# A change to a kernel

A Trainium2 kernel in raw Bass. Each change is traced through the code before it is run; then its result is given, and at the end why.

## The inputs

From the reference program:

~~~python
kernel_name = 'mk_adaln_ffn_d1_seqx_r4_70ee34'
~~~

The reference program's inputs, by name, type and shape:

~~~text
x: float32 [64, 64, 512]
itok_B_0_7: int32 [64]
fside_8xS_0: float32 [8, 64]
L0_cond_weights: float32 [8, 64, 64]
L0_ffn_gate_weight: float32 [16, 512]
L0_ffn_expert_bias: float32 [16]
L0_ffn_gate_proj: float32 [16, 256, 512]
L0_ffn_up_proj: float32 [16, 256, 512]
L0_ffn_down_proj: float32 [16, 512, 256]
L0_ffn_shared_gate: float32 [256, 512]
L0_ffn_shared_up: float32 [256, 512]
L0_ffn_shared_down: float32 [512, 256]
~~~

## The kernel

This version passes the check below.

~~~python
from contextlib import ExitStack
import concourse.bass as bass
from concourse import mybir
F32 = mybir.dt.float32
F32R = mybir.dt.float32r
I32 = mybir.dt.int32
U32 = mybir.dt.uint32
ALU = mybir.AluOpType
ACT = mybir.ActivationFunctionType
AX = mybir.AxisListType
P = 128
B, C, H = 64, 64, 512
N = B * C
NT = N // P
E, TOPK = 16, 4
NG, GS, TOPG = 4, 4, 2
SCALING = 2.5
I = 256
HK, IK = H // P, I // P
UP = HK * 2 * I
EW = UP + IK * H
SPLITS = 3
NS = 8
NR = (N * TOPK + E * (P - 1)) // P
NRP = NR + NR % 2
RING = 4
BIG = 3.0e38
class Tile:
    def __init__(self, rnd, slot):
        self.rnd, self.slot = rnd, slot
    def __add__(self, d):
        return Tile(self.rnd + (self.slot + d) // RING, (self.slot + d) % RING)
    def done(self, d=0):
        return self.rnd * RING + (self.slot + d)
def tile_at(n):
    return Tile(n // RING, n % RING)
def run_tiles(eng, first, head, rounds, tail, step):
    for n in range(first, first + head):
        step(tile_at(n), n)
    start = first + head
    with eng.Fori(0, rounds) as turn:
        for j in range(RING):
            step(Tile(turn + (start + j) // RING, (start + j) % RING), None)
    for n in range(start + RING * rounds, start + RING * rounds + tail):
        step(tile_at(n), n)
def build(nc, x, itok, fside, cond_w, gate_w, expert_bias, ffn_w, out):
    x_rows = x.rearrange("b c t -> (b c) t")
    h_rows = nc.dram_tensor("h_rows", [N + P, H + E], F32).ap()
    with ExitStack() as ctx:
        def sb(name, shape, dt=F32):
            return ctx.enter_context(nc.sbuf_tensor(name, shape, dt))
        def ps(name):
            return ctx.enter_context(nc.psum_tensor(name, [P, 512], F32))
        def sem(name):
            return ctx.enter_context(nc.semaphore(name))
        ident = sb("ident", [P, P])
        before = sb("before", [P, P])
        ones = sb("ones", [P, P])
        key16 = sb("key16", [P, E])
        iota_lane = sb("iota_lane", [P, P])
        iota_tile = sb("iota_tile", [P, NRP])
        iota_full = sb("iota_full", [P, NT])
        token1 = sb("token1", [P, NT])
        pad_row = sb("pad_row", [P, 1])
        part_no = sb("part_no", [P, 1])
        itok_row = sb("itok_row", [1, B], I32)
        itok8 = sb("itok8", [NS, B], I32)
        subj1h = sb("subj1h", [NS, B])
        fside2 = sb("fside2", [NS, 2 * C])
        bias_tok = sb("bias_tok", [P, NT])
        gate_sb = sb("gate_sb", [P, HK * E])
        ebias = sb("ebias", [P, E])
        raw_w = sb("raw_w", [P, 2 * EW])
        split_w = sb("split_w", [P, SPLITS * 2 * EW], F32R)
        cond_sb = sb("cond_sb", [P, NS * C])
        x_ring = sb("x_ring", [P, RING, H])
        cw_ring = sb("cw_ring", [P, RING, P])
        tok_ring = sb("tok_ring", [P, RING, H + E])
        aT = sb("aT", [P, 2, H])
        xT_hi = sb("xT_hi", [P, 2, H], F32R)
        xT_lo = sb("xT_lo", [P, 2, H], F32R)
        silu, hid = aT[:, :, 0:I], aT[:, :, I:2 * I]
        hidT_hi = sb("hidT_hi", [P, 2, I], F32R)
        hidT_lo = sb("hidT_lo", [P, 2, I], F32R)
        y_ring = sb("y_ring", [P, RING, H])
        zeros = y_ring[:].rearrange("p r h -> p (r h)")[:, 0:H + E]
        gidx_s = [sb(f"gidx{s}", [P, 1], U32) for s in range(RING)]
        sidx_s = [sb(f"sidx{s}", [P, 1], U32) for s in range(RING)]
        scores = sb("scores", [P, NT * E])
        passing = [raw_w[:, EW + k * NT * E:EW + (k + 1) * NT * E] for k in range(TOPK + 2)]
        assert (TOPK + 2) * NT * E <= EW
        biased, t0, chosen = passing[0], passing[1], passing[2:]
        t1 = sb("t1", [P, NT * E])
        mask = sb("mask", [P, NT * E])
        small = [aT[:, k % 2, k // 2 * NT * NG:(k // 2 + 1) * NT * NG] for k in range(6)]
        red = sb("red", [P, NT])
        red2 = sb("red2", [P, NT])
        weights_te = sb("weights_te", [P, NT, E])
        slot_f = sb("slot_f", [P, NT, TOPK])
        slot_i = sb("slot_i", [P, NT * TOPK], I32)
        part_i = sb("part_i", [P, NT * TOPK], I32)
        slot_tile = sb("slot_tile", [P, NT, TOPK])
        slot_lane = sb("slot_lane", [P, NT, TOPK])
        e0 = sb("e0", [P, E])
        e1 = sb("e1", [P, E])
        tiles_e = sb("tiles_e", [P, E])
        size_key = sb("size_key", [P, E])
        rank2 = sb("rank2", [P, E])
        used = sb("used", [P, E])
        n_used = sb("n_used", [P, 1])
        big = sb("big", [P, E])
        turn_e = sb("turn_e", [P, E])
        col_tmp = sb("col_tmp", [E, E])
        used_col, start_col, end_col, turn_col = [sb(f"expert_col{k}", [E, 1]) for k in range(4)]
        begun = sb("begun", [E, NR])
        running = sb("running", [E, NR])
        takes = sb("takes", [E, E + SPLITS + 1])
        n_tiles = sb("n_tiles", [1, 1])
        turn_f = sb("turn_f", [1, NR + 1])
        prep_f = sb("prep_f", [1, NR])
        prep_t = sb("prep_t", [1, NR])
        order = sb("order", [1, E + SPLITS + 1], I32)
        eid = sb("eid", [1, NR], I32)
        turn_i = sb("turn_i", [1, NR + 1], I32)
        woff = sb("woff", [1, NR], I32)
        need = sb("need", [1, NR], I32)
        live = sb("live", [1, E + 1], I32)
        prep_odd = sb("prep_odd", [1, NR], I32)
        prep_third = sb("prep_third", [1, NR], I32)
        opens = sb("opens", [1, NR], I32)
        prep = sb("prep", [1, NR], I32)
        lane1h = sb("lane1h", [P, 2, TOPK, P], F32R)
        entry = sb("entry", [P, 2, TOPK, NRP], F32R)
        idx_all = sb("idx_all", [P, NR], U32)
        pad_tmp = sb("pad_tmp", [P, NR])
        psT = [ps(f"psT{i}") for i in range(2)]
        psGU = [ps(f"psGU{i}") for i in range(2)]
        psY = [ps(f"psY{i}") for i in range(2)]
        psH = ps("psH")
        psM = ps("psM")
        consts = sem("consts")
        pool_step = sem("pool_step")
        small_loaded = sem("small_loaded")
        raw_loaded = sem("raw_loaded")
        shared_loaded = sem("shared_loaded")
        high_ready = sem("high_ready")
        low_a_done = sem("low_a_done")
        low_b_done = sem("low_b_done")
        x_loaded = [sem(f"x_loaded{s}") for s in range(RING)]
        x_in = [sem(f"x_in{s}") for s in range(RING)]
        cond_w_ready = sem("cond_w_ready")
        weights_ready = sem("weights_ready")
        weights_stored = sem("weights_stored")
        xhi_ready = sem("xhi_ready")
        hidhi_ready = sem("hidhi_ready")
        subj_ready = sem("subj_ready")
        bias_ps = sem("bias_ps")
        cond_done = sem("cond_done")
        h_ready = sem("h_ready")
        h_stored = [sem(f"h_stored{s}") for s in range(RING)]
        pads_stored = sem("pads_stored")
        a_xposed = sem("a_xposed")
        a_xT_ready = sem("a_xT_ready")
        logits_done = sem("logits_done")
        scored = sem("scored")
        dve = sem("dve")
        mask_ready = sem("mask_ready")
        prefix_done = sem("prefix_done")
        expert_tab = sem("expert_tab")
        turns_ready = sem("turns_ready")
        turns_summed = sem("turns_summed")
        entry_ready = sem("entry_ready")
        table_done = sem("table_done")
        slots_ready = sem("slots_ready")
        h_loaded = [sem(f"h_loaded{s}") for s in range(RING)]
        gathered = [sem(f"gathered{s}") for s in range(RING)]
        out_stored = [sem(f"out_stored{s}") for s in range(RING)]
        scattered = [sem(f"scattered{s}") for s in range(RING)]
        idx_copied = sem("idx_copied")
        pool_clear = sem("pool_clear")
        sp_clear = sem("sp_clear")
        xposed = sem("xposed")
        xT_ready = sem("xT_ready")
        gu_done = sem("gu_done")
        silu_ready = sem("silu_ready")
        hid_ready = sem("hid_ready")
        hid_xposed = sem("hid_xposed")
        hidT_ready = sem("hidT_ready")
        down_done = sem("down_done")
        y_ready = sem("y_ready")
        SMALL = 8 * 16
        COND = (0, RING, NT // RING - 1, 2)
        SHARED = (0, RING, NT // RING - 2, RING)
        TURNS = (NR - 4) // RING
        ROUTED = (NT, NR - 3 - RING * TURNS, TURNS, 3)
        LAST = NT + NR - 1
        FIRST_LOADS = [0, 2, NT - RING]
        assert FIRST_LOADS[2] >= NT - SHARED[3] and (E - len(FIRST_LOADS)) % 2
        HIGH_A, LOW_A = UP // 2, EW // 2
        def split_slot(odd, third, start=0, size=EW):
            return (raw_w[:, bass.ds(odd * EW + start, size)], split_w[:, bass.ds(third * (2 * EW) + start, size)],
                    split_w[:, bass.ds(third * (2 * EW) + (EW + start), size)])
        def rows(t, ap):
            return ap[bass.ds(t.done() * P, P), 0:H]
        block = ctx.enter_context(nc.Block())
        @block.sync
        def _(sp):
            sp.dma_start(itok_row[:], itok.unsqueeze(0)).then_inc(small_loaded, 16)
            sp.dma_start(itok8[:], itok.partition_broadcast(NS)).then_inc(small_loaded, 16)
            for half in range(2):
                sp.dma_start(fside2[:, half * C:(half + 1) * C], fside).then_inc(small_loaded, 16)
                sp.dma_start(cond_sb[half * C:(half + 1) * C, :].rearrange("c (n d) -> c n d", d=C),
                             cond_w.rearrange("n c d -> c n d")).then_inc(small_loaded, 16)
            sp.dma_start(gate_sb[:], gate_w).then_inc(small_loaded, 16)
            sp.dma_start(ebias[:], expert_bias.partition_broadcast(P)).then_inc(small_loaded, 16)
            def load_x(t, n):
                if n is None or n >= RING:
                    sp.wait_ge(cond_done, t.done(1 - RING))
                sp.dma_start(x_ring[:, t.slot, :], rows(t, x_rows)).then_inc(x_in[t.slot], 16)
            for n in range(RING):
                load_x(tile_at(n), n)
            def cond_step(t, n):
                if n is None or n + RING < NT:
                    load_x(t + RING, None if n is None else n + RING)
                elif n + RING == NT:
                    sp.dma_start(raw_w[:, 0:EW], ffn_w[E]).then_inc(shared_loaded, 16)
                sp.wait_ge(h_ready, t.done(1))
                sp.dma_start(rows(t, h_rows), tok_ring[:, t.slot, 0:H]).then_inc(h_stored[t.slot], 16)
            run_tiles(sp, 0, RING, NT // RING - 2, RING, cond_step)
            for s in range(RING):
                sp.wait_ge(h_stored[s], 16 * (NT // RING))
            def load_h(t):
                sp.dma_start(tok_ring[:, t.slot, 0:H], rows(t, h_rows)).then_inc(h_loaded[t.slot], 16)
            def load_residual(t):
                sp.dma_start(x_ring[:, t.slot, :], rows(t, x_rows)).then_inc(x_loaded[t.slot], 16)
            sp.wait_ge(cond_done, NT)
            for n in range(RING):
                load_residual(tile_at(n))
            sp.wait_ge(a_xposed, NT)
            for n in range(RING - 1):
                load_h(tile_at(n))
            def load_raw(turn, odd):
                expert = sp.value_load(order[0:1, bass.ds(turn, 1)], min_val=0, max_val=E - 1)
                sp.dma_start(raw_w[:, odd * EW:(odd + 1) * EW],
                             ffn_w[bass.ds(expert, 1), :, :].rearrange("o p w -> (o p) w")
                             ).then_inc(raw_loaded, 16)
            sp.wait_ge(expert_tab, 1)
            def shared_step(t, n):
                if n in FIRST_LOADS:
                    turn = 1 + FIRST_LOADS.index(n)
                    if turn > 1:
                        sp.wait_ge(raw_loaded, 16 * (turn - 1))
                        sp.wait_ge(low_a_done, turn - 1)
                        sp.wait_ge(low_b_done, turn - 1)
                    load_raw(turn, turn % 2)
                if n is None or n + 3 < NT:
                    if n is None or n > 0:
                        sp.wait_ge(xposed, t.done())
                    load_h(t + 3)
                sp.wait_ge(y_ready, t.done(1))
                sp.dma_start(rows(t, out), y_ring[:, t.slot, :]).then_inc(out_stored[t.slot], 16)
                if n is None or n + RING < NT:
                    load_residual(t + RING)
            run_tiles(sp, *SHARED, shared_step)
            def turn_step(turn, odd):
                with sp.If(sp.value_load(live[0:1, bass.ds(turn, 1)], min_val=0, max_val=1)):
                    sp.wait_ge(raw_loaded, (turn + -1) * 16)
                    sp.sem_inc(sp_clear, 1)
                    sp.wait_ge(low_a_done, turn + -1)
                    sp.sem_inc(sp_clear, 1)
                    sp.wait_ge(low_b_done, turn + -1)
                    sp.sem_inc(sp_clear, 1)
                    load_raw(turn, odd)
            with sp.Fori(0, (E - len(FIRST_LOADS)) // 2) as pair:
                for j in range(2):
                    turn_step(pair * 2 + (len(FIRST_LOADS) + 1 + j), j)
            turn_step(E, 0)
        @block.gpsimd
        def _(pool):
            count = [0]
            def link(ins):
                count[0] += 1
                ins.then_inc(pool_step, 1)
                pool.wait_ge(pool_step, count[0])
            link(pool.memset(cw_ring[:], 0.0))
            link(pool.memset(zeros, 0.0))
            link(pool.memset(ident[:], 0.0))
            link(pool.memset(ones[:], 1.0))
            link(pool.affine_select(out=ident[:], in_=ident[:], compare_op=ALU.not_equal, fill=1.0,
                                    base=0, pattern=[[-1, P]], channel_multiplier=1))
            link(pool.affine_select(out=before[:], in_=ones[:], compare_op=ALU.is_gt, fill=0.0,
                                    base=0, pattern=[[1, P]], channel_multiplier=-1))
            def iota(t, step, base, per_partition):
                link(pool.iota(t[:], [[step, t.shape[1]]], base=base, channel_multiplier=per_partition,
                               allow_small_or_imprecise_dtypes=True))
            iota(key16, -1, E, 0)
            iota(iota_lane, 1, 0, 0)
            iota(iota_tile, 1, 0, 0)
            iota(iota_full, P, 0, 0)
            iota(token1, P, 1, 1)
            iota(pad_row, 0, N + 1, 1)
            iota(part_no, 0, 0, 1)
            pool.sem_inc(consts, 1)
            pool.dma_start(h_rows[N:N + P, :], zeros).then_inc(pads_stored, 16)
            pool.dma_start(out[N:N + P, :], zeros[:, 0:H]).then_inc(pads_stored, 16)
            pool.wait_ge(small_loaded, SMALL)
            def cond_step(t, n):
                for half in range(2):
                    subject = pool.value_load(itok_row[0:1, bass.ds(t.done() * 2 + half, 1)],
                                              min_val=0, max_val=NS - 1)
                    if half == 0 and (n is None or n >= RING):
                        pool.wait_ge(cond_done, t.done(1 - RING))
                        pool.sem_inc(pool_clear, 1)
                    a, b = half * C, half * C + C
                    pool.tensor_copy(cw_ring[a:b, t.slot, a:b],
                                     cond_sb[a:b, bass.ds(subject * C, C)]).then_inc(cond_w_ready, 1)
            run_tiles(pool, COND[0], COND[1], COND[2], 0, cond_step)
            def split_low(odd, third, turn):
                pool.wait_ge(high_ready, turn * 2 + 2)
                for start, size, done in ((0, LOW_A, low_a_done), (LOW_A, EW - LOW_A, low_b_done)):
                    raw, high, low = split_slot(odd, third, start, size)
                    pool.tensor_tensor(low, raw, high.bitcast(F32), ALU.subtract).then_inc(done, 1)
            pool.wait_ge(cond_w_ready, 2 * NT)
            split_low(0, 0, 0)
            pool.wait_ge(weights_ready, 1)
            pool.dma_start(h_rows[0:N, H:H + E].rearrange("(c p) e -> p c e", p=P), weights_te[:]
                           ).then_inc(weights_stored, 16)
            split_low(1, 1, 1)
            split_low(0, 2, 2)
            pool.wait_ge(weights_stored, 16)
            pool.wait_ge(slots_ready, 1)
            pool.wait_ge(pads_stored, 32)
            for s in range(RING):
                pool.wait_ge(h_stored[s], 16 * (NT // RING))
                pool.wait_ge(out_stored[s], 16 * (NT // RING))
            def copy_idx(dst, t, nth):
                pool.tensor_copy(dst[:], idx_all[:, bass.ds(t.done(-NT), 1)]).then_inc(idx_copied, 1)
                pool.wait_ge(idx_copied, nth)
            def gather(t, nth):
                copy_idx(gidx_s[t.slot], t, nth)
                pool.sem_inc(pool_clear, 1)
                pool.indirect_dma_start(tok_ring[:, t.slot, :], None, h_rows[:, :],
                                        bass.IndirectOffsetOnAxis(gidx_s[t.slot][:], 0)
                                        ).then_inc(gathered[t.slot], 16)
            def scatter(t, n, nth):
                copy_idx(sidx_s[t.slot], t, nth)
                pool.wait_ge(y_ready, t.done(1))
                pool.sem_inc(pool_clear, 1)
                if n != NT:
                    with pool.If(pool.value_load(opens[0:1, bass.ds(t.done(-NT), 1)], min_val=0, max_val=1)):
                        for s in range(RING):
                            if n is None or n >= NT + RING or s < t.slot:
                                pool.wait_ge(scattered[s], (t.rnd - NT // RING + (1 if s < t.slot else 0)) * 16)
                        pool.sem_inc(pool_clear, 1)
                pool.indirect_dma_start(out[:, :], bass.IndirectOffsetOnAxis(sidx_s[t.slot][:], 0),
                                        y_ring[:, t.slot, :], None, compute_op=ALU.add
                                        ).then_inc(scattered[t.slot], 16)
            pool.wait_ge(xposed, NT)
            for n in range(3):
                gather(tile_at(NT + n), n + 1)
            def routed_step(t, n):
                r = t.done(-NT)
                if n is None or n + 3 <= LAST:
                    if n != NT:
                        pool.wait_ge(hid_ready, t.done())
                    gather(t + 3, r * 2 + (4 if n == NT else 3))
                    nth = r * 2 + 4
                else:
                    nth = 2 * (NR - 3) + 3 + (n - (LAST - 2))
                if n != NT:
                    scatter(t + -1, None if n is None else n - 1, nth)
                    next_weights(r + -1)
            def next_weights(r):
                turn = pool.value_load(prep[0:1, bass.ds(r, 1)], min_val=0, max_val=E)
                with pool.If(turn):
                    odd = pool.value_load(prep_odd[0:1, bass.ds(r, 1)], min_val=0, max_val=1)
                    third = pool.value_load(prep_third[0:1, bass.ds(r, 1)], min_val=0, max_val=SPLITS - 1)
                    raw, high, low = split_slot(odd, third, 0, LOW_A)
                    pool.wait_ge(high_ready, turn * 2 + 2)
                    pool.sem_inc(pool_clear, 1)
                    pool.tensor_tensor(low, raw, high.bitcast(F32), ALU.subtract).then_inc(low_a_done, 1)
            run_tiles(pool, *ROUTED, routed_step)
            scatter(tile_at(LAST), LAST, 2 * NR)
            for s in range(RING):
                pool.wait_ge(scattered[s], 16 * ((NR + RING - 1 - s) // RING))
        @block.scalar
        def _(act):
            def cond_step(t, n):
                if n is None or 1 <= n <= NT:
                    act.wait_ge(a_xposed, t.done())
                    if n is None or n >= 3:
                        act.wait_ge(logits_done, t.done(-2))
                    act.activation(aT[:, (t.slot + 1) % 2, :], psT[(t.slot + 1) % 2][:], ACT.Copy
                                   ).then_inc(a_xT_ready, 1)
                if n is None or n >= 2:
                    act.wait_ge(logits_done, t.done(-1))
                    act.activation(scores[:, bass.ds(t.done(-2) * E, E)], psGU[t.slot % 2][:, 0:E],
                                   ACT.Sigmoid).then_inc(scored, 1)
            run_tiles(act, *COND, cond_step)
            def copy_xT(t, n):
                act.wait_ge(xposed, t.done(1))
                if n is None or n >= 2:
                    act.wait_ge(gu_done, t.done(-1))
                act.activation(xT_hi[:, t.slot % 2, :], psT[t.slot % 2][:], ACT.Copy).then_inc(xhi_ready, 1)
            def copy_hidT(t, n):
                act.wait_ge(hid_xposed, t.done(1))
                if n is None or n >= 2:
                    act.wait_ge(down_done, t.done(-1))
                act.activation(hidT_hi[:, t.slot % 2, :], psH[:, 0:I], ACT.Copy).then_inc(hidhi_ready, 1)
            def split_high(odd, third):
                raw, high, low = split_slot(odd, third)
                act.activation(high, raw, ACT.Copy).then_inc(high_ready, 2)
            def next_weights(t, first_part):
                turn = act.value_load(prep[0:1, bass.ds(t.done(-NT), 1)], min_val=0, max_val=E)
                with act.If(turn):
                    odd = act.value_load(prep_odd[0:1, bass.ds(t.done(-NT), 1)], min_val=0, max_val=1)
                    third = act.value_load(prep_third[0:1, bass.ds(t.done(-NT), 1)], min_val=0, max_val=SPLITS - 1)
                    raw, high, low = split_slot(odd, third, 0 if first_part else HIGH_A,
                                                HIGH_A if first_part else EW - HIGH_A)
                    if first_part:
                        act.wait_ge(raw_loaded, turn * 16)
                        act.wait_ge(gu_done, t.done())
                    else:
                        act.wait_ge(down_done, t.done())
                    act.activation(high, raw, ACT.Copy).then_inc(high_ready, 1)
            def ffn(run, last, routed):
                first = run[0]
                def step(t, n):
                    if n != first:
                        copy_hidT(t + -1, None if n is None else n - 1)
                    if n is None or n < last:
                        copy_xT(t + 1, None if n is None else n + 1)
                    if routed and n != first:
                        next_weights(t + -1, False)
                    act.wait_ge(gu_done, t.done(1))
                    if n is None or n >= 2:
                        act.wait_ge(hid_ready, t.done(-1))
                    act.activation(silu[:, t.slot % 2, :], psGU[t.slot % 2][:, 0:I], ACT.Silu
                                   ).then_inc(silu_ready, 1)
                    if routed:
                        next_weights(t, True)
                    elif n == RING - 1:
                        act.wait_ge(raw_loaded, 16)
                        split_high(1, 1)
                    elif n == NT - RING:
                        act.wait_ge(raw_loaded, 32)
                        split_high(0, 2)
                copy_xT(tile_at(first), first)
                run_tiles(act, *run, step)
                copy_hidT(tile_at(last), last)
            act.wait_ge(shared_loaded, 16)
            split_high(0, 0)
            ffn(SHARED, NT - 1, False)
            act.wait_ge(expert_tab, 1)
            ffn(ROUTED, LAST, True)
        @block.tensor
        def _(pe):
            pe.wait_ge(consts, 1)
            pe.wait_ge(small_loaded, SMALL)
            pe.wait_ge(subj_ready, 1)
            subj = subj1h[:, :].rearrange("n (c two) -> n two c", two=2)
            for half in range(2):
                mm = pe.matmul(psH[:, half * NT:(half + 1) * NT], fside2[:], subj[:, half, :],
                               start=True, stop=True)
            mm.then_inc(bias_ps, 1)
            def transposes(dst, src, parts):
                for k in range(parts):
                    mm = pe.transpose(dst[:, k * P:(k + 1) * P], src[:, k * P:(k + 1) * P], ident[:])
                return mm
            def cond_step(t, n):
                if n is None or n < NT:
                    pe.wait_ge(x_in[t.slot], (t.rnd + 1) * 16)
                    pe.wait_ge(cond_w_ready, t.done(1) * 2)
                    if n is None or n >= 2:
                        pe.wait_ge(h_ready, t.done(-1))
                    pe.matmul(psY[t.slot % 2][:], cw_ring[:, t.slot, :], x_ring[:, t.slot, :],
                              start=True, stop=True).then_inc(cond_done, 1)
                if n is None or 1 <= n <= NT:
                    u = t + -1
                    pe.wait_ge(h_ready, t.done())
                    if n is None or n >= 3:
                        pe.wait_ge(a_xT_ready, t.done(-2))
                    transposes(psT[u.slot % 2], tok_ring[:, u.slot, 0:H], HK).then_inc(a_xposed, 1)
                if n is None or n >= 2:
                    pe.wait_ge(a_xT_ready, t.done(-1))
                    if n is None or n >= 4:
                        pe.wait_ge(scored, t.done(-3))
                    for k in range(HK):
                        mm = pe.matmul(psGU[t.slot % 2][:, 0:E], aT[:, t.slot % 2, k * P:(k + 1) * P],
                                       gate_sb[:, k * E:(k + 1) * E], start=(k == 0), stop=(k == HK - 1))
                    mm.then_inc(logits_done, 1)
            run_tiles(pe, *COND, cond_step)
            pe.wait_ge(scored, NT)
            pe.wait_ge(mask_ready, 1)
            pe.matmul(psH[:], before[:], mask[:], start=True, stop=True)
            pe.matmul(psM[:], ones[:], mask[:], start=True, stop=True).then_inc(prefix_done, 1)
            pe.wait_ge(turns_ready, 1)
            for lhs, table, at in ((ones, begun, 0), (part_no, running, NR), (part_no, takes, 2 * NR)):
                mm = pe.matmul(psM[0:1, at:at + table.shape[1]], lhs[0:E, 0:1], table[:], start=True, stop=True)
            mm.then_inc(turns_summed, 1)
            pe.wait_ge(low_a_done, 1)
            pe.wait_ge(low_b_done, 1)
            def xpose(t, n, routed):
                if routed:
                    pe.wait_ge(gathered[t.slot], (t.rnd - (NT // RING - 1)) * 16)
                else:
                    pe.wait_ge(h_loaded[t.slot], (t.rnd + 1) * 16)
                if n is None or n >= 2:
                    pe.wait_ge(xT_ready, t.done(-1))
                transposes(psT[t.slot % 2], tok_ring[:, t.slot, 0:H], HK).then_inc(xposed, 1)
            def xpose_hid(t, n):
                pe.wait_ge(hid_ready, t.done(1))
                if n is None or n >= 1:
                    pe.wait_ge(hidT_ready, t.done())
                transposes(psH, hid[:, t.slot % 2, :], IK).then_inc(hid_xposed, 1)
            def weights(t, routed):
                if not routed:
                    return lambda col: split_w[:, col:col + H]
                at = pe.value_load(woff[0:1, bass.ds(t.done(-NT), 1)], min_val=0, max_val=(SPLITS - 1) * 2 * EW)
                return lambda col: split_w[:, bass.ds(at + col, H)]
            def split_product(dst, high, low, slot, parts, w, col):
                for k in range(parts):
                    c = slice(k * P, (k + 1) * P)
                    for a, at in ((high, 0), (high, EW), (low, 0)):
                        mm = pe.matmul(dst, a[:, slot, c], w(at + col + k * H), start=(k == 0 and a is high and at == 0),
                                       stop=(k == parts - 1 and a is low))
                return mm
            def gate_up(t, n, w, needed):
                if needed is not None:
                    pe.wait_ge(low_a_done, needed)
                    pe.wait_ge(low_b_done, needed)
                pe.wait_ge(xT_ready, t.done(1))
                if n is None or n >= 2:
                    pe.wait_ge(hid_ready, t.done(-1))
                split_product(psGU[t.slot % 2][:], xT_hi, xT_lo, t.slot % 2, HK, w, 0).then_inc(gu_done, 1)
            def down(t, n, w):
                pe.wait_ge(hidT_ready, t.done(1))
                if n is None or n >= 2:
                    pe.wait_ge(y_ready, t.done(-1))
                split_product(psY[t.slot % 2][:], hidT_hi, hidT_lo, t.slot % 2, IK, w, UP).then_inc(down_done, 1)
            def fill_slots(t, n):
                pe.wait_ge(entry_ready, t.done(1))
                for k in range(TOPK):
                    mm = pe.matmul(psM[:, 0:NRP], lane1h[:, t.slot % 2, k, :], entry[:, t.slot % 2, k, :],
                                   start=(n == 0 and k == 0), stop=(n == NT - 1 and k == TOPK - 1),
                                   skip_group_check=True)
                mm.then_inc(table_done, 1)
            def ffn(run, last, routed):
                first = run[0]
                def step(t, n):
                    prev = None if n is None else n - 1
                    w = weights(t, routed)
                    needed = None
                    if routed:
                        needed = pe.value_load(need[0:1, bass.ds(t.done(-NT), 1)], min_val=1, max_val=E + 1)
                    w_prev = weights(t + -1, routed) if n != first else None
                    if n is None or n < last:
                        xpose(t + 1, None if n is None else n + 1, routed)
                    if n != first:
                        xpose_hid(t + -1, prev)
                    gate_up(t, n, w, needed)
                    if n != first:
                        down(t + -1, prev, w_prev)
                        if not routed:
                            fill_slots(t + -1, prev)
                xpose(tile_at(first), first, routed)
                run_tiles(pe, *run, step)
                w = weights(tile_at(last), routed)
                xpose_hid(tile_at(last), last)
                down(tile_at(last), last, w)
                if not routed:
                    fill_slots(tile_at(last), last)
            ffn(SHARED, NT - 1, False)
            pe.wait_ge(expert_tab, 1)
            ffn(ROUTED, LAST, True)
        @block.vector
        def _(v):
            count = [0]
            def link(ins):
                count[0] += 1
                ins.then_inc(dve, 1)
                v.wait_ge(dve, count[0])
            def tt(o, a, b, op):
                link(v.tensor_tensor(o, a, b, op))
            v.wait_ge(consts, 1)
            v.wait_ge(small_loaded, SMALL)
            v.tensor_scalar(subj1h[:], itok8[:], part_no[0:NS, 0:1], None, ALU.is_equal).then_inc(subj_ready, 1)
            v.wait_ge(bias_ps, 1)
            for half in range(2):
                a, b = half * C, half * C + C
                link(v.tensor_copy(bias_tok[a:b, :], psH[a:b, half * NT:(half + 1) * NT]))
            def cond_step(t, n):
                v.wait_ge(cond_done, t.done(1))
                if n is None or n >= RING:
                    v.wait_ge(h_stored[t.slot], t.rnd * 16)
                    v.wait_ge(a_xposed, t.done(1 - RING))
                v.tensor_scalar(tok_ring[:, t.slot, 0:H], psY[t.slot % 2][:], bias_tok[:, bass.ds(t.done(), 1)],
                                None, ALU.add).then_inc(h_ready, 1)
            run_tiles(v, COND[0], COND[1], COND[2], 0, cond_step)
            def per_chunk(ap, n):
                return ap.rearrange("p (c n) -> p c n", n=n)
            def spread(ap, n):
                return ap.unsqueeze(2).to_broadcast([P, ap.shape[1], n])
            def over_chunks(ap):
                return ap.unsqueeze(1).to_broadcast([P, NT, ap.shape[1]])
            def pick(onehot, values, n, keys, again):
                val, one, tmp = per_chunk(values, n), per_chunk(onehot, n), per_chunk(t1[:, 0:NT * n], n)
                link(v.tensor_reduce(red[:], val, AX.X, ALU.max))
                tt(tmp, val, spread(red[:], n), ALU.is_equal)
                tt(tmp, tmp, over_chunks(keys), ALU.mult)
                link(v.tensor_reduce(red2[:], tmp, AX.X, ALU.max))
                tt(one, tmp, spread(red2[:], n), ALU.is_equal)
                if again:
                    link(v.scalar_tensor_tensor(out=values, in0=onehot, scalar=-BIG, in1=values,
                                                op0=ALU.mult, op1=ALU.add))
            v.wait_ge(scored, NT)
            tt(per_chunk(biased[:], E), per_chunk(scores[:], E), over_chunks(ebias[:]), ALU.add)
            four = biased[:, :].rearrange("p (g j) -> p j g", j=GS)
            hi1, lo1, hi2, lo2, s4, s5 = small
            tt(hi1, four[:, 0, :], four[:, 1, :], ALU.max)
            tt(lo1, four[:, 0, :], four[:, 1, :], ALU.min)
            tt(hi2, four[:, 2, :], four[:, 3, :], ALU.max)
            tt(lo2, four[:, 2, :], four[:, 3, :], ALU.min)
            tt(s4, hi1, hi2, ALU.max)
            tt(s5, hi1, hi2, ALU.min)
            tt(lo1, lo1, lo2, ALU.max)
            tt(s5, s5, lo1, ALU.max)
            tt(s4, s4, s5, ALU.add)
            pick(hi1, s4, NG, key16[:, E - NG:E], True)
            pick(hi2, s4, NG, key16[:, E - NG:E], False)
            tt(hi1, hi1, hi2, ALU.add)
            link(v.tensor_scalar(hi1, hi1, -1.0, BIG, ALU.add, ALU.mult))
            by_group = biased[:, :].rearrange("p (g j) -> p g j", j=GS)
            tt(by_group, by_group, spread(hi1, GS), ALU.add)
            for k in range(TOPK):
                pick(chosen[k][:], biased[:], E, key16[:], k < TOPK - 1)
            tt(mask[:], chosen[0][:], chosen[1][:], ALU.add)
            tt(t0[:], chosen[2][:], chosen[3][:], ALU.add)
            v.tensor_tensor(mask[:], mask[:], t0[:], ALU.add).then_inc(mask_ready, 1)
            v.wait_ge(mask_ready, 1)
            by_token = weights_te[:].rearrange("p c e -> p (c e)")
            tt(by_token, mask[:], scores[:], ALU.mult)
            link(v.tensor_reduce(red[:], weights_te[:], AX.X, ALU.add))
            link(v.tensor_scalar(red[:], red[:], 1e-20, None, ALU.add))
            link(v.reciprocal(red[:], red[:]))
            tt(weights_te[:], weights_te[:], spread(red[:], E), ALU.mult)
            v.tensor_scalar(by_token, by_token, SCALING, None, ALU.mult).then_inc(weights_ready, 1)
            v.wait_ge(prefix_done, 1)
            link(v.tensor_copy(t0[:], psM[:]))
            src, dst = t0, t1
            d = 1
            while d < NT:
                v.tensor_copy(dst[:, 0:d * E], src[:, 0:d * E])
                tt(dst[:, d * E:], src[:, d * E:], src[:, 0:(NT - d) * E], ALU.add)
                src, dst = dst, src
                d *= 2
            total = src[:, (NT - 1) * E:NT * E]
            steps = biased[:, :].rearrange("p (e j) -> p e j", j=NT)
            tt(steps, spread(total, NT), iota_full[:].unsqueeze(1).to_broadcast([P, E, NT]), ALU.is_gt)
            link(v.tensor_reduce(tiles_e[:], steps, AX.X, ALU.add))
            link(v.scalar_tensor_tensor(out=size_key[:], in0=total, scalar=float(E), in1=key16[:],
                                        op0=ALU.mult, op1=ALU.add))
            pairs = biased[:, 0:E * E].rearrange("p (e j) -> p e j", j=E)
            def of_e(ap):
                return ap.unsqueeze(2).to_broadcast([P, E, E])
            def of_j(ap):
                return ap.unsqueeze(1).to_broadcast([P, E, E])
            tt(pairs, of_j(size_key[:]), of_e(size_key[:]), ALU.is_gt)
            link(v.tensor_reduce(rank2[:], pairs, AX.X, ALU.add))
            link(v.tensor_scalar(rank2[:], rank2[:], 2.0, None, ALU.mult))
            link(v.tensor_scalar(used[:], tiles_e[:], 0.0, None, ALU.is_gt))
            link(v.tensor_reduce(n_used[:], used[:], AX.X, ALU.add))
            link(v.tensor_scalar(big[:], rank2[:], n_used[:, 0:1], None, ALU.is_lt))
            link(v.tensor_scalar(e0[:], rank2[:], -1.0, n_used[:, 0:1], ALU.mult, ALU.add))
            link(v.tensor_scalar(e0[:], e0[:], n_used[:, 0:1], None, ALU.add))
            link(v.tensor_scalar(e1[:], rank2[:], 1.0, None, ALU.add))
            tt(e1[:], e1[:], e0[:], ALU.subtract)
            tt(e1[:], e1[:], big[:], ALU.mult)
            tt(e0[:], e0[:], e1[:], ALU.add)
            tt(turn_e[:], e0[:], used[:], ALU.mult)
            starts, ends = e0, e1
            tt(pairs, of_j(turn_e[:]), of_e(turn_e[:]), ALU.is_lt)
            tt(pairs, pairs, of_j(tiles_e[:]), ALU.mult)
            link(v.tensor_reduce(starts[:], pairs, AX.X, ALU.add))
            tt(ends[:], starts[:], tiles_e[:], ALU.add)
            for col, row in ((used_col, used), (start_col, starts), (end_col, ends), (turn_col, turn_e)):
                tt(col_tmp[:], row[0:E, :], ident[0:E, 0:E], ALU.mult)
                link(v.tensor_reduce(col[:], col_tmp[:], AX.X, ALU.add))
            tiles = iota_tile[0:E, 0:NR]
            link(v.tensor_scalar(begun[:], tiles, start_col[:, 0:1], used_col[:, 0:1], ALU.is_ge, ALU.mult))
            link(v.tensor_scalar(running[:], tiles, end_col[:, 0:1], used_col[:, 0:1], ALU.is_ge, ALU.mult))
            tt(running[:], begun[:], running[:], ALU.subtract)
            link(v.tensor_scalar(starts[:], starts[:], float(P), None, ALU.mult))
            link(v.tensor_reduce(n_tiles[:], tiles_e[0:1, :], AX.X, ALU.add))
            link(v.tensor_tensor(dst[:], src[:], psM[:], ALU.subtract))
            v.tensor_scalar(takes[:], iota_tile[0:E, 0:E + SPLITS + 1], turn_col[:, 0:1], None, ALU.is_equal
                            ).then_inc(turns_ready, 1)
            tt(dst[:], dst[:], psH[:], ALU.add)
            tt(per_chunk(dst[:], E), per_chunk(dst[:], E), over_chunks(starts[:]), ALU.add)
            for k in range(TOPK):
                tt(src[:], chosen[k][:], dst[:], ALU.mult)
                link(v.tensor_reduce(slot_f[:, :, k], per_chunk(src[:], E), AX.X, ALU.add))
            link(v.tensor_copy(slot_i[:], slot_f[:].rearrange("p c k -> p (c k)")))
            link(v.tensor_scalar(part_i[:], slot_i[:], P.bit_length() - 1, None, ALU.logical_shift_right))
            link(v.tensor_copy(slot_tile[:].rearrange("p c k -> p (c k)"), part_i[:]))
            link(v.tensor_scalar(part_i[:], slot_i[:], P - 1, None, ALU.bitwise_and))
            link(v.tensor_copy(slot_lane[:].rearrange("p c k -> p (c k)"), part_i[:]))
            v.wait_ge(turns_summed, 1)
            link(v.memset(turn_f[:, 0:1], 0.0))
            link(v.tensor_copy(turn_f[:, 1:NR + 1], psM[0:1, 0:NR]))
            link(v.tensor_copy(eid[:], psM[0:1, NR:2 * NR]))
            link(v.tensor_copy(order[:], psM[0:1, 2 * NR:2 * NR + E + SPLITS + 1]))
            turn_t = turn_f[:, 1:NR + 1]
            link(v.tensor_scalar(need[:], turn_t, 1.0, None, ALU.add))
            link(v.tensor_scalar(live[:], iota_tile[0:1, 0:E + 1], n_used[0:1, 0:1], None, ALU.is_le))
            def remainder(o, turn):
                link(v.tensor_scalar(turn_i[:, 0:NR], turn, 86.0, None, ALU.mult))
                link(v.tensor_scalar(turn_i[:, 0:NR], turn_i[:, 0:NR], 8, None, ALU.logical_shift_right))
                link(v.scalar_tensor_tensor(out=o, in0=turn_i[:, 0:NR], scalar=-float(SPLITS), in1=turn,
                                            op0=ALU.mult, op1=ALU.add))
            remainder(woff[:], turn_t)
            link(v.tensor_scalar(woff[:], woff[:], float(2 * EW), None, ALU.mult))
            tt(prep_t[:], turn_t, turn_f[:, 0:NR], ALU.not_equal)
            link(v.tensor_scalar(prep_f[:], iota_tile[0:1, 0:NR], n_tiles[:, 0:1], None, ALU.is_ge))
            tt(opens[:], prep_t[:], prep_f[:], ALU.max)
            link(v.tensor_scalar(prep_f[:], turn_t, float(SPLITS - 1), None, ALU.add))
            tt(prep_t[:], prep_t[:], prep_f[:], ALU.mult)
            link(v.tensor_scalar(prep_f[:], prep_f[:], n_used[0:1, 0:1], None, ALU.is_le))
            tt(prep_t[:], prep_t[:], prep_f[:], ALU.mult)
            link(v.tensor_copy(prep[:], prep_t[:]))
            remainder(prep_third[:], prep_t[:])
            v.tensor_scalar(prep_odd[:], prep[:], 1, None, ALU.bitwise_and).then_inc(expert_tab, 1)
            def split_x(t):
                v.wait_ge(xhi_ready, t.done(1))
                v.tensor_tensor(xT_lo[:, t.slot % 2, :], psT[t.slot % 2][:], xT_hi[:, t.slot % 2, :].bitcast(F32),
                                ALU.subtract).then_inc(xT_ready, 1)
            def split_hid(t):
                v.wait_ge(hidhi_ready, t.done(1))
                v.tensor_tensor(hidT_lo[:, t.slot % 2, :], psH[:, 0:I], hidT_hi[:, t.slot % 2, :].bitcast(F32),
                                ALU.subtract).then_inc(hidT_ready, 1)
            def mix(t, n, expert):
                v.wait_ge(silu_ready, t.done(1))
                if n is None or n >= 2:
                    v.wait_ge(hid_xposed, t.done(-1))
                half = t.slot % 2
                gate, up = silu[:, half, :], psGU[half][:, I:2 * I]
                if expert is None:
                    ins = v.tensor_tensor(hid[:, half, :], gate, up, ALU.mult)
                else:
                    ins = v.scalar_tensor_tensor(out=hid[:, half, :], in0=gate,
                                                 scalar=tok_ring[:, t.slot, bass.ds(expert + H, 1)],
                                                 in1=up, op0=ALU.mult, op1=ALU.mult)
                ins.then_inc(hid_ready, 1)
            def finish(t, n, routed):
                v.wait_ge(down_done, t.done(1))
                if routed:
                    if n is None or n >= NT + RING:
                        v.wait_ge(scattered[t.slot], (t.rnd - NT // RING) * 16)
                    else:
                        v.wait_ge(out_stored[t.slot], 16 * (NT // RING))
                    v.tensor_copy(y_ring[:, t.slot, :], psY[t.slot % 2][:]).then_inc(y_ready, 1)
                else:
                    if n is None or n >= RING:
                        v.wait_ge(out_stored[t.slot], t.rnd * 16)
                    elif n < 2:
                        v.wait_ge(pads_stored, 32)
                    v.wait_ge(x_loaded[t.slot], (t.rnd + 1) * 16)
                    v.tensor_tensor(y_ring[:, t.slot, :], psY[t.slot % 2][:], x_ring[:, t.slot, :],
                                    ALU.add).then_inc(y_ready, 1)
            def make_entries(t, n):
                c = t.done()
                if n is None or n >= 2:
                    v.wait_ge(table_done, t.done(-1))
                half = t.slot % 2
                lanes = slot_lane[:, bass.ds(c, 1), :].rearrange("p o k -> p (o k)")
                v.tensor_tensor(lane1h[:, half], iota_lane[:].unsqueeze(1).to_broadcast([P, TOPK, P]),
                                lanes.unsqueeze(2).to_broadcast([P, TOPK, P]), ALU.is_equal)
                for k in range(TOPK):
                    ins = v.tensor_scalar(entry[:, half, k, :], iota_tile[:],
                                          slot_tile[:, bass.ds(c, 1), k:k + 1].rearrange("p o k -> p (o k)"),
                                          token1[:, bass.ds(c, 1)], ALU.is_equal, ALU.mult)
                ins.then_inc(entry_ready, 1)
            def next_weights(r):
                turn = v.value_load(prep[0:1, bass.ds(r, 1)], min_val=0, max_val=E)
                with v.If(turn):
                    odd = v.value_load(prep_odd[0:1, bass.ds(r, 1)], min_val=0, max_val=1)
                    third = v.value_load(prep_third[0:1, bass.ds(r, 1)], min_val=0, max_val=SPLITS - 1)
                    raw, high, low = split_slot(odd, third, LOW_A, EW - LOW_A)
                    v.wait_ge(high_ready, turn * 2 + 2)
                    v.wait_ge(low_b_done, turn)
                    v.tensor_tensor(low, raw, high.bitcast(F32), ALU.subtract).then_inc(low_b_done, 1)
            def ffn(run, last, routed):
                first = run[0]
                def step(t, n):
                    expert = None
                    if routed:
                        expert = v.value_load(eid[0:1, bass.ds(t.done(-NT), 1)], min_val=0, max_val=E - 1)
                    if n != first:
                        split_hid(t + -1)
                    if n is None or n < last:
                        split_x(t + 1)
                    if routed and (n is None or n >= first + 2):
                        next_weights(t.done(-NT - 2))
                    mix(t, n, expert)
                    if n != first:
                        finish(t + -1, None if n is None else n - 1, routed)
                    if not routed:
                        make_entries(t, n)
                split_x(tile_at(first))
                run_tiles(v, *run, step)
                split_hid(tile_at(last))
                finish(tile_at(last), last, routed)
            ffn(SHARED, NT - 1, False)
            v.wait_ge(table_done, NT)
            link(v.tensor_scalar(pad_tmp[:], psM[:, 0:NR], 0.0, pad_row[:, 0:1], ALU.is_equal, ALU.mult))
            v.scalar_tensor_tensor(out=idx_all[:], in0=psM[:, 0:NR], scalar=-1.0, in1=pad_tmp[:],
                                   op0=ALU.add, op1=ALU.add).then_inc(slots_ready, 1)
            ffn(ROUTED, LAST, True)
def kernel(x, itok_B_0_7, fside_8xS_0, L0_cond_weights, L0_ffn_gate_weight, L0_ffn_expert_bias,
           L0_ffn_gate_proj, L0_ffn_up_proj, L0_ffn_down_proj, L0_ffn_shared_gate, L0_ffn_shared_up,
           L0_ffn_shared_down):
    import numpy as np
    import concourse.bacc as bacc
    from concourse.bass_utils import run_bass_kernel_spmd as run
    def columns(w):
        e, n, k = w.shape
        return w.transpose(0, 2, 1).reshape(e, k // P, P, n).transpose(0, 2, 1, 3)
    gate = np.concatenate([L0_ffn_gate_proj, np.asarray(L0_ffn_shared_gate)[None]])
    up = np.concatenate([L0_ffn_up_proj, np.asarray(L0_ffn_shared_up)[None]])
    down = np.concatenate([L0_ffn_down_proj, np.asarray(L0_ffn_shared_down)[None]])
    ffn_w = np.concatenate([np.concatenate([columns(gate), columns(up)], axis=3).reshape(E + 1, P, UP),
                            columns(down).reshape(E + 1, P, IK * H)], axis=2)
    arrays = {
        "x": np.ascontiguousarray(x),
        "itok": np.ascontiguousarray(itok_B_0_7),
        "fside": np.ascontiguousarray(fside_8xS_0),
        "cond_w": np.ascontiguousarray(L0_cond_weights),
        "gate_w": np.ascontiguousarray(columns(np.asarray(L0_ffn_gate_weight)[None])[0].reshape(P, HK * E)),
        "expert_bias": np.ascontiguousarray(L0_ffn_expert_bias),
        "ffn_w": np.ascontiguousarray(ffn_w),
    }
    nc = bacc.Bacc("TRN2", target_bir_lowering=False, num_devices=1)
    args = [nc.dram_tensor(n, a.shape, mybir.dt.from_np(a.dtype), kind="ExternalInput").ap()
            for n, a in arrays.items()]
    out = nc.dram_tensor("out", [N + P, H], F32, kind="ExternalOutput").ap()
    build(nc, *args, out)
    r = run(nc, [arrays], core_ids=[0])
    return r.results[0]["out"][:N].reshape(B, C, H)
~~~

## The check

Each version is built for the chip and then run in the instruction-level simulator with its race detector on. The run must end, and the outputs must be finite and agree with the reference within bounds. A version can fail by a data race, a semaphore race, a deadlock, NaN or inf, wrong values, a read of memory that it has not written, or a refusal by the build. The simulator fills memory that was never written with NaN and refuses most reads of bytes that still belong to an earlier tile.

## Change 1, to the kernel above

~~~diff
--- before.py
+++ after.py
@@ -23,7 +23,8 @@
 NS = 8
 NR = (N * TOPK + E * (P - 1)) // P
 NRP = NR + NR % 2
-RING = 4
+RING = 8
+AHEAD = 6
 BIG = 3.0e38
 class Tile:
     def __init__(self, rnd, slot):
@@ -191,8 +192,8 @@
         SMALL = 8 * 16
         COND = (0, RING, NT // RING - 1, 2)
         SHARED = (0, RING, NT // RING - 2, RING)
-        TURNS = (NR - 4) // RING
-        ROUTED = (NT, NR - 3 - RING * TURNS, TURNS, 3)
+        TURNS = (NR - AHEAD - RING) // RING
+        ROUTED = (NT, NR - AHEAD - RING * TURNS, TURNS, AHEAD)
         LAST = NT + NR - 1
         FIRST_LOADS = [0, 2, NT - RING]
         assert FIRST_LOADS[2] >= NT - SHARED[3] and (E - len(FIRST_LOADS)) % 2
@@ -253,10 +254,10 @@
                         sp.wait_ge(low_a_done, turn - 1)
                         sp.wait_ge(low_b_done, turn - 1)
                     load_raw(turn, turn % 2)
-                if n is None or n + 3 < NT:
+                if n is None or n + RING - 1 < NT:
                     if n is None or n > 0:
                         sp.wait_ge(xposed, t.done())
-                    load_h(t + 3)
+                    load_h(t + (RING - 1))
                 sp.wait_ge(y_ready, t.done(1))
                 sp.dma_start(rows(t, out), y_ring[:, t.slot, :]).then_inc(out_stored[t.slot], 16)
                 if n is None or n + RING < NT:
@@ -356,17 +357,17 @@
                                         y_ring[:, t.slot, :], None, compute_op=ALU.add
                                         ).then_inc(scattered[t.slot], 16)
             pool.wait_ge(xposed, NT)
-            for n in range(3):
+            for n in range(AHEAD):
                 gather(tile_at(NT + n), n + 1)
             def routed_step(t, n):
                 r = t.done(-NT)
-                if n is None or n + 3 <= LAST:
+                if n is None or n + AHEAD <= LAST:
                     if n != NT:
-                        pool.wait_ge(hid_ready, t.done())
-                    gather(t + 3, r * 2 + (4 if n == NT else 3))
-                    nth = r * 2 + 4
+                        pool.wait_ge(hid_ready, t.done(AHEAD - RING + 1))
+                    gather(t + AHEAD, r * 2 + AHEAD + (1 if n == NT else 0))
+                    nth = r * 2 + AHEAD + 1
                 else:
-                    nth = 2 * (NR - 3) + 3 + (n - (LAST - 2))
+                    nth = NR - AHEAD + r
                 if n != NT:
                     scatter(t + -1, None if n is None else n - 1, nth)
                     next_weights(r + -1)
~~~

### Trace

1. The hunks in order.
- Constants: `RING` goes from 4 to 8 and `AHEAD = 6` is new. This resizes `x_ring`, `cw_ring`, `tok_ring`, `y_ring`, `gidx_s`, `sidx_s` and the seven per-slot semaphore lists.
- `TURNS` and `ROUTED`: head, rounds and tail of the routed loop.
- SP `shared_step`: `load_h` distance becomes `RING - 1`.
- Pool first gathers: 3 becomes `AHEAD`.
- Pool `routed_step`: the bound on `hid_ready`, the gather distance, and three count expressions for `idx_copied`.

2. Space. Per partition, `raw_w` is 24576 and `split_w` is 73728, together 98304. The rings are 16384 + 4096 + 16896 + 16384 = 53760. `aT`, `xT_*` and `hidT_*` give 16384. `scores`, `t1`, `mask` and `weights_te` give 8192. `lane1h` and `entry` give 8704. Constants, inputs and `cond_sb` are about 6.7 KB, and slot tables, expert rows and turn tables about 12.8 KB. The total is near 205000 bytes. The Trainium skill's SBUF page puts the usable size near 208 KiB, 212992 bytes, so about 8 KB remain. Semaphores: 7 lists of 8 plus some 45 single ones, about 100 of the 256 on the core, of which some are reserved.

3. Loop ranges. `NT // RING` = 4. `COND` = (0, 8, 3, 2) gives 8 + 24 + 2 = 34 steps, or 32 with tail 0. `SHARED` = (0, 8, 2, 8) gives 32. `NR` = 18416 // 128 = 143, so `TURNS` = (143 - 14) // 8 = 16, the head is 143 - 6 - 128 = 9 and the tail is 6, for 143 steps. `LAST` = 174. The head covers 32..40, the Fori 41..168, the tail 169..174. Is a `n is None` branch taken too early? The first such step scatters and finishes tile 40 = `NT + RING`, which is exactly where the full waits are valid.

4. Cond phase with 8 slots. SP loads x tile n + 8 after `cond_done` reaches n + 1. Pool rewrites `cw_ring` for n after `cond_done` >= n - 7, meaning tile n - 8 was read. Vector rewrites `tok_ring` after `h_stored[slot]` >= 16 * rnd and `a_xposed` >= n - 7. These bounds all follow `RING`. Slot parity still equals tile parity, so the two-deep buffers and PSUM banks keep their order.

5. Shared phase. Tiles 0..6 are loaded first; step 0 loads tile 7. Step n loads tile n + 7 into slot (n - 1) % 8 after `xposed` >= n, which says tile n - 1 was transposed. Step 24 loads tile 31 and step 25 stops. `FIRST_LOADS` = [0, 2, 24], and 24 >= 32 - 8, so the assertion holds. Scalar splits turn 1 at n = 7 and turn 2 at n = 24. Does SP at n = 24 wait on something behind it? It needs `low_a_done` >= 2, from `split_low(1, 1, 1)`, which needs `high_ready` 4 from step 7. No cycle.

6. Gather reuse of `tok_ring`. Step n gathers tile n + 6 into the slot of tile n - 2. The wait is `hid_ready` >= n + (6 - 8 + 1) = n - 1, so `mix` of tile n - 2 is done, and its `gu_done` follows its transposes. Step 33 fills slot 7, last used by tile 31, already covered by `xposed` >= 32. Step 34 fills slot 0 after `hid_ready` >= 33. The looser bound closes the reuse exactly.

7. Per-slot totals. `gathered[slot]` is waited at (rnd - 3) * 16, which is 16 at rnd 4. `out_stored` ends at 64 per slot. The final `scattered` waits are 18 * 16 for slots 0..6 and 17 * 16 for slot 7, matching 143 = 17 * 8 + 7.

8. Count of `idx_copied`, head and body. Six first gathers use 1..6. Step r = 0 gathers as 7 = 0 + 6 + 1. Step r = 1: gather 2 + 6 = 8, scatter 2 + 7 = 9. Step r = 2: 10 and 11. The last gathering step is n = 168, r = 136: gather 278, scatter 279. Independently, 143 gathers plus 136 scatters give 279.

9. Tail count. Step n = 169 has r = 137 and no gather; its scatter is copy 280. The changed line is `nth = NR - AHEAD + r` = 143 - 6 + 137 = 274. Did the earlier expression agree with true counting? At r = 140 it gave 2 * 140 + 3 = 283 = 143 + 140, so the true value is `NR + r`. The new one is six too small.

10. Consequence. `copy_idx` issues `pool.tensor_copy(dst[:], idx_all[...])` and then `pool.wait_ge(idx_copied, nth)` with 274, while the semaphore already stood at 279 after the previous step's wait. The wait is met before this copy finishes. All six tail steps behave so: values 274..279 against needed 280..285.

11. Does anything else order the copy before `indirect_dma_start` reads `sidx_s[t.slot]`? `pool.wait_ge(y_ready, t.done(1))` concerns Vector's copy of the output tile, not Pool's own index copy. `pool.sem_inc(pool_clear, 1)` is not tied to completion of the copy. The `opens` waits concern earlier scatters only. The Trainium skill's GPSIMD page says consecutive Pool instructions are no barrier between the Q7 cores and asks for a wait on the producer's semaphore. The index column spans 128 partitions, written by eight cores, while the DMA's descriptors come from a pair of them. So the write of `sidx_s` and its read by the scatter are unordered.

12. Could it show first as something else? The low wait cannot hang, since it is already met. A stale index would be the one of tile t - 8 in that slot, giving misplaced adds, but `y_ready` is normally late enough for a 128-by-1 copy to land. The final scatter uses `2 * NR` = 286, the right count, but comes after the six weak ones. The semaphore has one in-order producer, so no competing increments meet a wait.

13. Weighing. Rings, space, loop ranges, gather reuse and body counts all close. The tail expression leaves six index copies with no wait before the scatters that read them; this missing order exists on every schedule. The race detector is expected to report an unordered write and read of a `sidx` buffer at n = 169. Wrong values are a weaker possibility.

Verdict before the run: it fails with a data race (chance of passing: 5 in 100).

### Result

The version failed with a data race.

~~~text
RaceCondition: Single-core race (core 0)
READ(sidx0) without proper synchronization with prior op WRITE(sidx0) which is Pool instruction #664, but this READ is only synchronized with Pool instructions through #662.
Prior Instruction I-3301 :  PL TensorCopy out=[dt.uint32@sidx0_set:[[1, 128], [1, 1]]] in=[dt.uint32@idx_all_set+136:[[143, 128], [1, 1]]]  update:S[idx_copied]++1
Current Instruction I-3329 :  PL DMACopy out=[dt.float32@out_set:[[512, 4224], [1, 512]]] in=[dt.float32@y_ring_set:[[4096, 128], [1, 512]], dt.uint32@sidx0_set:[[1, 128], [1, 1]], R[Pool_last_index_3326]] queue=qPoolDynamic mode=Copy oob_is_err=True cce_op=AluOpType.add single_packet=False ant_dge_precooked=False  update:S[scattered0]+=16
~~~

## Trying a fix

Steps 9 to 11 of the trace found this. The write is TensorCopy #664 into `sidx0`, from `idx_all` column 136, tile 168; Pool is synchronised only through #662. It is copy 280, while `NR - AHEAD + r` gives 274 at r = 137; the tail needs `NR + r`.

~~~diff
--- before.py
+++ after.py
@@ -368,5 +368,5 @@
                     nth = r * 2 + AHEAD + 1
                 else:
-                    nth = NR - AHEAD + r
+                    nth = NR + r
                 if n != NT:
                     scatter(t + -1, None if n is None else n - 1, nth)
~~~

At r = 137 to 142 the wait becomes 280 to 285, one above the copies already counted each time, and the last scatter asks for 286 = `2 * NR`. Each awaited copy is issued just before its wait, so no deadlock follows. Head and body counts stay as they were and reach 279. The remaining risk is a fault in the last six scatters or in the output values that the stopped run never reached; it looks small. Chance of passing: 94 in 100.

The patched version passed the check.

The run confirms that the tail copies are now ordered before the scatters that read them, and that no fault was hidden behind the first one; the patched version was not run on a chip. The patch cures the fault: each tail wait asks for exactly its own copy, so no order beyond the needed one is added. Nothing of the change is given up, neither `RING = 8` nor `AHEAD = 6`. The head, body and final counts needed no mending.

## Why change 1 failed

The nearest rule is on the Trainium skill's GPSIMD page: successive Pool instructions are no barrier between Q7 cores, and the page asks for a wait on the producer's semaphore before a read of another core's partitions; here the scatter's read of `sidx0` had neither a wait that covers the copy nor an explicit drain before it. Before the change the tail expression was exact, 283 = 143 + 140 at n = 172. Descriptors come from a pair of cores while eight write the index column.

The trace in hindsight. The forecast was right, by the true cause. Steps 9 to 11 decided it, and they hold. The pass of the patched version bears out the finding of step 2 that the buffers fit, the loop ranges in step 3 and the slot reuse in steps 4 to 7, for the simulator only. Step 12's view that the copy would normally land in time stays a guess; not run.

To carry over. When a prefetch distance changes and waits use hand-counted ordinals on one semaphore, count the increments up to the first epilogue step and compare with the wait value there. A value already reached leaves the copy unordered with the DMA that reads it, unless something else orders the two.
